# A change to a kernel

A Trainium2 kernel in raw Bass. Each change is traced through the code before it is run; then its result is given, and at the end why.

## The inputs

From the reference program:

~~~python
kernel_name = 'mk_dlrm_tower_d1_rec_r8_d0b268'
~~~

The reference program's inputs, by name, type and shape:

~~~text
dense_ctx: float32 [512, 16]
ids: int32 [512, 39]
tbl_0: float32 [125000, 16]
tbl_1: float32 [1250, 16]
tbl_2: float32 [1000, 16]
tbl_3: float32 [125000, 16]
tbl_4: float32 [1000, 16]
tbl_5: float32 [1250, 16]
tbl_6: float32 [1250, 16]
tbl_7: float32 [125000, 16]
tbl_8: float32 [1000, 16]
tbl_9: float32 [125000, 16]
tbl_10: float32 [1000, 16]
tbl_11: float32 [12500, 16]
tbl_12: float32 [1000, 16]
tbl_13: float32 [1000, 16]
tbl_14: float32 [12500, 16]
tbl_15: float32 [12500, 16]
tbl_16: float32 [125000, 16]
tbl_17: float32 [12500, 16]
tbl_18: float32 [12500, 16]
tbl_19: float32 [1000, 16]
tbl_20: float32 [125000, 16]
tbl_21: float32 [1000, 16]
tbl_22: float32 [125000, 16]
tbl_23: float32 [125000, 16]
tbl_24: float32 [1000, 16]
tbl_25: float32 [1000, 16]
tbl_26: float32 [1000, 16]
tbl_27: float32 [12500, 16]
tbl_28: float32 [125000, 16]
tbl_29: float32 [12500, 16]
tbl_30: float32 [1000, 16]
tbl_31: float32 [1000, 16]
tbl_32: float32 [12500, 16]
tbl_33: float32 [1250, 16]
tbl_34: float32 [125000, 16]
tbl_35: float32 [12500, 16]
tbl_36: float32 [125000, 16]
tbl_37: float32 [1250, 16]
tbl_38: float32 [1250, 16]
W_top1: float32 [272, 512]
b_top1: float32 [512]
W_top2: float32 [512, 256]
b_top2: float32 [256]
W_top3: float32 [256, 1]
L0_rec_W0: float32 [1521, 128]
L0_rec_W1: float32 [4992, 128]
~~~

## The kernel

This version passes the check below. Lines that stand in the diff are not repeated here, as marked.

~~~python
from contextlib import ExitStack
# ... lines 2 to 68 stand in the diff
        eye_bf = sb("eye_bf", [128, 128], BF16)
        same_sb = sb("same_sb", [128, CHUNK])
        pair_w = sb("pair_w", [ROWS, PASSES, MAPS])
        mirror_w = sb("mirror_w", [ROWS, PASSES, MAPS])
        pair_hi = sb("pair_hi", [ROWS, PASSES, MAPS], F32R)
        pair_lo = sb("pair_lo", [ROWS, PASSES, MAPS], F32R)
# ... lines 75 to 89 stand in the diff
        prod_lo = [sb(f"prod_lo{i}", [ROWS, UNIT], F32R) for i in range(BUFFERS)]
# ... lines 91 to 154 stand in the diff
            sp.dma_start(rot_f32[:, :], rotations).then_inc(consts_in, 16)
            sp.dma_start(eye_sb[:, :], eye).then_inc(consts_in, 16)
            sp.dma_start(same_sb[:, :], same_row).then_inc(consts_in, 16)
            full = (PASSES - 1) * ROWS
            for dst, src in ((pair_w, W0_pairs), (mirror_w, W0_mirror)):
                sp.dma_start(dst[:, 0:PASSES - 1, :],
                             src[0:full, :].rearrange("(t p) o -> p t o", p=ROWS)).then_inc(pairs_in, 16)
                sp.dma_start(dst[0:LAST_ROWS, PASSES - 1, :], src[full:full + LAST_ROWS, :]).then_inc(pairs_in, 16)
            sp.dma_start(w1_sb[:, :, :], W1.rearrange("(m n) o -> n m o", n=MAPS)).then_inc(w1_in, 16)
            sp.dma_start(wt1[:, :, :], W_top1[0:2 * MAPS, :].rearrange("(k p) h -> p k h", p=128)).then_inc(top_in, 16)
            sp.dma_start(wt1_dense[:, :], W_top1[2 * MAPS:2 * MAPS + DENSE, :]).then_inc(top_in, 16)
            sp.dma_start(wt2[:, :, :], W_top2.rearrange("(k p) h -> p k h", p=128)).then_inc(top_in, 16)
            sp.dma_start(wt3[:, :], W_top3).then_inc(top_in, 16)
# ... lines 168 to 403 stand in the diff
    from concourse.bass_utils import run_bass_kernel_spmd
    field = np.arange(ROWS) % FIELDS
    distance = np.arange(ROWS) // FIELDS
    shifts = [0 * distance] + [PER_PASS * k + distance for k in range(PASSES)]
    rotations = np.concatenate([(field[:, None] == (field + s)[None, :] % FIELDS) for s in shifts], axis=1)
    eye = np.eye(128, dtype=np.float32)
    same_row = (np.arange(128)[:, None] // DIM == np.arange(CHUNK)[None, :])
    W0 = np.asarray(inputs["L0_rec_W0"]).reshape(FIELDS, FIELDS, MAPS)
    m = np.tile(np.arange(FIELDS), SHIFTS)
    n = (m + np.repeat(np.arange(SHIFTS), FIELDS)) % FIELDS
    arrays = {
        "ids": np.asarray(inputs["ids"]),
        **{f"tbl_{f}": np.asarray(inputs[f"tbl_{f}"]) for f in range(FIELDS)},
        "W0_pairs": np.ascontiguousarray(W0[m, n]),
        "W0_mirror": np.ascontiguousarray(W0[n, m]),
        "W1": np.asarray(inputs["L0_rec_W1"]),
        "dense_t": np.ascontiguousarray(np.asarray(inputs["dense_ctx"]).T),
        "W_top1": np.asarray(inputs["W_top1"]),
        "W_top2": np.asarray(inputs["W_top2"]),
        **{name: np.ascontiguousarray(np.asarray(inputs[name]).reshape(-1, 128).T)
           for name in ("b_top1", "b_top2", "W_top3")},
        "rotations": rotations.astype(np.float32),
        "eye": eye,
        "same_row": same_row.astype(np.float32),
    }
    nc = bacc.Bacc("TRN2", target_bir_lowering=False, num_devices=1)
    ap = {name: nc.dram_tensor(name, a.shape, mybir.dt.from_np(a.dtype), kind="ExternalInput").ap()
          for name, a in arrays.items()}
    out = nc.dram_tensor("out", (BATCH, 1), F32, kind="ExternalOutput").ap()
    build(nc, ap["ids"], [ap[f"tbl_{f}"] for f in range(FIELDS)], ap["W0_pairs"], ap["W0_mirror"], ap["W1"],
          ap["dense_t"], ap["W_top1"], ap["b_top1"], ap["W_top2"], ap["b_top2"], ap["W_top3"],
          ap["rotations"], ap["eye"], ap["same_row"], out)
    result = run_bass_kernel_spmd(nc, [arrays], core_ids=[0])
    return result.results[0]["out"]
~~~

## The check

Each version is built for the chip and then run in the instruction-level simulator with its race detector on. The run must end, and the outputs must be finite and agree with the reference within bounds. A version can fail by a data race, a semaphore race, a deadlock, NaN or inf, wrong values, a read of memory that it has not written, or a refusal by the build. The simulator fills memory that was never written with NaN and refuses most reads of bytes that still belong to an earlier tile.

## Change 1, to the kernel above

~~~diff
--- before.py
+++ after.py
@@ -2,67 +2,94 @@
 import concourse.bass as bass
 from concourse import mybir
 F32 = mybir.dt.float32
+F32R = mybir.dt.float32r
 BF16 = mybir.dt.bfloat16
-F32R = mybir.dt.float32r
 I32 = mybir.dt.int32
 ALU = mybir.AluOpType
 ACT = mybir.ActivationFunctionType
 BATCH, FIELDS, DIM, MAPS = 512, 39, 16, 128
 DENSE, HID1, HID2 = 16, 512, 256
+H1, H2 = HID1 // 128, HID2 // 128
 TILE = 128
-TURNS, HALVES = 2, 2
-TURN_ROWS = HALVES * TILE
+TILES = BATCH // TILE
 SHIFTS = FIELDS // 2 + 1
 PER_PASS = 3
 ROWS = PER_PASS * FIELDS
 PASSES = -(-SHIFTS // PER_PASS)
 LAST_ROWS = (SHIFTS - PER_PASS * (PASSES - 1)) * FIELDS
 UNITS = 4
-UNIT = TILE // UNITS * DIM
-UNIT_D = DIM // UNITS
+UNIT_B = TILE // UNITS
+UNIT = UNIT_B * DIM
+PART_D = DIM // UNITS
 CHUNK = 128 // DIM
-CHUNKS = TILE // CHUNK
-UNIT_CHUNKS = CHUNKS // UNITS
+UNIT_CHUNKS = UNIT_B // CHUNK
 AUG = FIELDS + 1
 SPLIT = ()
 LAG = 4
 BUFFERS = LAG + 1
-def turn_steps():
-    steps = []
-    for p in range(HALVES):
-        steps.append(("parts", p, 0, 0))
-        passes = [(u, k) for u in range(UNITS) for k in range(PASSES)]
-        waiting = []
-        for i in range(len(passes) + LAG):
-            if i < len(passes):
-                steps.append(("rotate", p, *passes[i]))
-            if waiting:
-                steps += waiting.pop(0)
-            if i >= LAG:
-                u, k = passes[i - LAG]
-                steps.append(("contract", p, u, k))
-                if k == PASSES - 1:
-                    own = range(u * UNIT_CHUNKS, (u + 1) * UNIT_CHUNKS)
-                    waiting = [[]] + [[("turn", p, c, 0)] * (c in own) + [("gram", p, c - 1, 0)] * (c - 1 in own)
-                                      for c in [*own, own[-1] + 1]]
-        steps += sum(waiting, [])
-    return steps
-STEPS = turn_steps()
-LAYER2, OUTPUT = ("layer2", 0, 0, 0), ("y", 0, 0, 0)
-HIDDEN = [("hidden", 0, i, 0) for i in range(HID1 // 128 + HID2 // 128)]
-def numbered(*which):
-    return {s: n for n, s in enumerate(s for s in STEPS if any(w(*s) for w in which))}
+SPLIT_AT = (30, 24, 21)
+SUM_GROUP = 3
+SUM_FROM = 8
+def finish_steps(t):
+    return ([("sum", t, m, 0) for m in range(0, FIELDS, SUM_GROUP)]
+            + [("hidden", t, k, 0) for k in range(H1 + H2)] + [("y", t, 0, 0)])
+def schedule():
+    steps = [("split", 0, 0, 0)] + [("parts", 0, g, 0) for g in range(UNITS)]
+    later = []
+    passes = [(u, k) for u in range(UNITS) for k in range(PASSES)]
+    finish = []
+    todo = [(t, i) for t in range(TILES) for i in range(len(passes))]
+    for at in range(len(todo) + LAG):
+        if at < len(todo):
+            t, i = todo[at]
+            if t and i == 0:
+                while at and prepared < t:
+                    steps += [("split", t, 0, 0)] + [("parts", t, g, 0) for g in range(UNITS)]
+                    prepared = t
+            elif t + 1 < TILES and i == SPLIT_AT[t]:
+                steps.append(("split", t + 1, 0, 0))
+            elif t + 1 < TILES and i == SPLIT_AT[t] + 2:
+                steps += [("parts", t + 1, g, 0) for g in range(UNITS)]
+                prepared = t + 1
+            if at == 0:
+                prepared = 0
+            steps.append(("rotate", t, *passes[i]))
+            if t and i == SUM_FROM:
+                finish = finish_steps(t - 1)
+            if finish:
+                steps.append(finish.pop(0))
+        if later:
+            steps += later.pop(0)
+        if at >= LAG:
+            t, i = todo[at - LAG]
+            u, k = passes[i]
+            steps.append(("contract", t, u, k))
+            if k == PASSES - 1:
+                own = range(u * UNIT_CHUNKS, (u + 1) * UNIT_CHUNKS)
+                later = [[]] + [[("turn", t, c, 0)] * (c in own) + [("gram", t, c - 1, 0)] * (c - 1 in own)
+                                for c in [*own, own[-1] + 1]]
+    return steps + finish + sum(later, []) + finish_steps(TILES - 1)
+STEPS = schedule()
+class Fills:
+    def __init__(self, banks):
+        self.banks, self.number, self.of, self.before, self.last = banks, {}, {}, {}, {}
+    def add(self, step, bank):
+        self.before[step] = self.last.get(bank)
+        self.last[bank] = self.number[step] = len(self.number)
+        self.of[step] = self.banks[bank]
+    def up_to(self, step):
+        return self.number[step] + 1
 def build(nc, ids, tables, W0_pairs, W0_mirror, W1, dense_t, W_top1, b_top1, W_top2, b_top2, W_top3,
           rotations, eye, same_row, out):
     ctx = ExitStack()
     with ctx:
         def sb(name, shape, dt=F32):
             return ctx.enter_context(nc.sbuf_tensor(name, shape, dt))
-        def ring(name, n=2):
+        def banks(name, n):
             return [ctx.enter_context(nc.psum_tensor(f"{name}{i}", [128, 512], F32)) for i in range(n)]
         def sem(name):
             return ctx.enter_context(nc.semaphore(name))
-        ids_sb = sb("ids_sb", [TILE, TURNS * HALVES, FIELDS], I32)
+        ids_sb = sb("ids_sb", [TILE, TILES, FIELDS], I32)
         rot_f32 = sb("rot_f32", [ROWS, (1 + PASSES) * ROWS])
         rot = sb("rot", [ROWS, 1 + PASSES, ROWS], BF16)
         eye_sb = sb("eye_sb", [128, 128])
@@ -75,15 +102,15 @@
         w1_sb = sb("w1_sb", [MAPS, FIELDS, MAPS])
         wt1 = sb("wt1", [128, 2, HID1])
         wt1_dense = sb("wt1_dense", [DENSE, HID1])
-        wt2 = sb("wt2", [128, HID1 // 128, HID2])
-        wt3 = sb("wt3", [128, HID2 // 128])
-        bt1 = sb("bt1", [128, HID1 // 128])
-        bt2 = sb("bt2", [128, HID2 // 128])
+        wt2 = sb("wt2", [128, H1, HID2])
+        wt3 = sb("wt3", [128, H2])
+        bt1 = sb("bt1", [128, H1])
+        bt2 = sb("bt2", [128, H2])
         dense_sb = sb("dense_sb", [DENSE, BATCH])
-        emb = [sb(f"emb{p}", [TILE, FIELDS, DIM]) for p in range(HALVES)]
+        emb = [sb(f"emb{i}", [TILE, FIELDS, DIM]) for i in range(2)]
         rest = sb("rest", [TILE, FIELDS, DIM])
         parts = sb("parts", [TILE, DIM, ROWS], BF16)
-        parts_t = sb("parts_t", [ROWS, TILE, DIM], BF16)
+        parts_t = [sb(f"parts_t{i}", [ROWS, TILE, DIM], BF16) for i in range(2)]
         left = sb("left", [ROWS, TILE * DIM])
         prod = [sb(f"prod{i}", [ROWS, UNIT]) for i in range(BUFFERS)]
         prod_hi = [sb(f"prod_hi{i}", [ROWS, UNIT], F32R) for i in range(BUFFERS)]
@@ -91,64 +118,65 @@
         x1 = sb("x1", [MAPS, TILE * DIM])
         turned = [sb(f"turned{i}", [128, MAPS + FIELDS]) for i in range(2)]
         blocks = [sb(f"blocks{i}", [128, CHUNK, AUG]) for i in range(2)]
-        gram = sb("gram", [MAPS, AUG, TURN_ROWS])
-        z2 = sb("z2", [MAPS, TURN_ROWS])
-        h1 = sb("h1", [128, HID1 // 128, TURN_ROWS])
-        h2 = sb("h2", [128, HID2 // 128, TURN_ROWS])
+        gram = [sb(f"gram{i}", [MAPS, AUG, TILE]) for i in range(2)]
+        z2 = sb("z2", [MAPS, TILE])
+        h1 = sb("h1", [128, H1, TILE])
+        h2 = sb("h2", [128, H2, TILE])
         y_sb = sb("y_sb", [1, BATCH])
-        ring_b = ring("ring_b")
-        ring_t = ring("ring_t")
-        ring_x = ring("ring_x")
-        ring_g = ring("ring_g")
-        fill_b = numbered(lambda kind, *_: kind == "rotate")
-        fill_t = {}
-        for kind, p, i, k in STEPS:
-            if kind == "parts":
-                fill_t |= {("parts", p, u, 0): len(fill_t) + u for u in range(UNITS)}
-            if (kind == "rotate" and k == 0) or kind == "turn":
-                fill_t[kind, p, i, k] = len(fill_t)
-        fill_x = numbered(lambda kind, p, i, k: kind == "contract" and k == PASSES - 1)
-        fill_x |= {s: len(fill_x) + i for i, s in enumerate(HIDDEN)}
-        fill_g = numbered(lambda kind, *_: kind == "gram")
-        fill_g |= {LAYER2: len(fill_g), OUTPUT: len(fill_g) + 1}
-        block_no = numbered(lambda kind, *_: kind == "turn")
-        split_no = numbered(lambda kind, p, i, k: kind == "rotate" and k in SPLIT)
-        ids_in = sem("ids_in")
-        consts_in = sem("consts_in")
-        pairs_in = sem("pairs_in")
-        w1_in = sem("w1_in")
-        top_in = sem("top_in")
-        out_done = sem("out_done")
-        gathered = [sem(f"gathered{p}") for p in range(HALVES)]
-        emb_free = sem("emb_free")
-        split_step = sem("split_step")
+        factors = Fills(banks("factors", 2))
+        turns = Fills(banks("turns", 2))
+        sums = Fills(banks("sums", 2))
+        grams = Fills(banks("grams", 1))
+        tops = Fills(banks("tops", 1))
+        remainders, diagonals = {}, {}
+        unit_bank = 0
+        for s in STEPS:
+            kind, t, i, k = s
+            if kind == "rotate":
+                factors.add(s, len(factors.number) % 2)
+                if k in SPLIT:
+                    remainders[s] = len(remainders)
+            if kind == "turn":
+                diagonals[s] = len(diagonals)
+            if kind in ("parts", "turn") or (kind == "rotate" and k == 0):
+                turns.add(s, len(turns.number) % 2)
+            if kind == "contract" and k == 0:
+                unit_bank = 1 - unit_bank
+                sums.add(s, unit_bank)
+            if kind == "hidden":
+                over = t == TILES - 1
+                sums.add(s, i % 2 if over else 1 - unit_bank)
+            if kind == "gram":
+                grams.add(s, 0)
+            if (kind == "sum" and i == 0) or kind == "y":
+                tops.add(s, 0)
+        ids_in, consts_in, pairs_in = sem("ids_in"), sem("consts_in"), sem("pairs_in")
+        w1_in, top_in, out_written = sem("w1_in"), sem("top_in"), sem("out_written")
+        TOP_IN = 7 * 16
+        gathered = [sem(f"gathered{i}") for i in range(2)]
+        emb_read = sem("emb_read")
+        own_step = sem("own_step")
         parts_ready = sem("parts_ready")
         consts_ready = sem("consts_ready")
         pair_w_ready = sem("pair_w_ready")
+        factors_full, factors_out = sem("factors_full"), sem("factors_out")
+        turns_full, turns_out = sem("turns_full"), sem("turns_out")
+        sums_full, sums_out = sem("sums_full"), sem("sums_out")
+        grams_full, grams_out = sem("grams_full"), sem("grams_out")
+        tops_full, tops_out = sem("tops_full"), sem("tops_out")
         hi_ready = sem("hi_ready")
         lo_ready = sem("lo_ready")
         blocks_ready = sem("blocks_ready")
-        b_full, b_done = sem("b_full"), sem("b_done")
-        t_full, t_done = sem("t_full"), sem("t_done")
-        x_full, x_done = sem("x_full"), sem("x_done")
-        g_full, g_done = sem("g_full"), sem("g_done")
-        FREE = 2
         block = ctx.enter_context(nc.Block())
-        def is_free(fills, h, step):
-            return h * len(fills) + (fills[step] + 1)
-        def is_full(fills, h, step):
-            return h * len(fills) + (fills[step] + 1)
-        def is_out(fills, h, step):
-            return h * len(fills) + (fills[step] + 1 + FREE)
-        def bank(banks, fills, step):
-            return banks[fills[step] % 2]
         def unit(step):
             return slice(step[2] * UNIT, (step[2] + 1) * UNIT)
         def pass_rows(k):
             return slice(0, ROWS if k < PASSES - 1 else LAST_ROWS)
         def buffer(buffers, step):
-            return buffers[(step[2] * PASSES + step[3]) % BUFFERS]
-        assert all(len(f) % 2 == 0 for f in (fill_b, fill_t, fill_x, fill_g))
+            _, t, u, k = step
+            return buffers[((t * UNITS + u) * PASSES + k) % BUFFERS]
+        def batch_rows(t):
+            return slice(t * TILE, (t + 1) * TILE)
         @block.sync
         def _(sp):
             sp.dma_start(ids_sb[:, :, :], ids.rearrange("(t p) f -> p t f", p=TILE)).then_inc(ids_in, 16)
@@ -168,236 +196,222 @@
             sp.dma_start(bt1[:, :], b_top1).then_inc(top_in, 16)
             sp.dma_start(bt2[:, :], b_top2).then_inc(top_in, 16)
             sp.dma_start(dense_sb[:, :], dense_t).then_inc(top_in, 16)
-            sp.wait_ge(g_done, TURNS * len(fill_g) + FREE)
-            sp.dma_start(out.rearrange("b one -> one b"), y_sb[:, :]).then_inc(out_done, 16)
-            sp.wait_ge(out_done, 16)
+            sp.wait_ge(tops_out, len(tops.number))
+            sp.dma_start(out.rearrange("b one -> one b"), y_sb[:, :]).then_inc(out_written, 16)
+            sp.wait_ge(out_written, 16)
         @block.gpsimd
         def _(pool):
             pool.wait_ge(ids_in, 16)
-            for t in range(TURNS * HALVES):
-                if t >= HALVES:
-                    pool.wait_ge(emb_free, t - HALVES + 1)
+            for t in range(TILES):
+                if t >= 2:
+                    pool.wait_ge(emb_read, t - 1)
                 for f in range(FIELDS):
                     nc.gpsimd.indirect_dma_start(
-                        emb[t % HALVES][:, f, :], None, tables[f],
-                        bass.IndirectOffsetOnAxis(ap=ids_sb[:, t, f:f + 1], axis=0)).then_inc(gathered[t % HALVES], 16)
+                        emb[t % 2][:, f, :], None, tables[f],
+                        bass.IndirectOffsetOnAxis(ap=ids_sb[:, t, f:f + 1], axis=0)).then_inc(gathered[t % 2], 16)
         @block.vector
         def _(dve):
-            steps = 0
-            def step(ins):
-                nonlocal steps
-                steps += 1
-                ins.then_inc(split_step, 1)
-                dve.wait_ge(split_step, steps)
-            dve.sem_inc(b_done, FREE)
+            own = 0
+            def then_wait(ins):
+                nonlocal own
+                own += 1
+                ins.then_inc(own_step, 1)
+                dve.wait_ge(own_step, own)
             dve.wait_ge(consts_in, 48)
             nc.vector.tensor_copy(rot[:, :, :], rot_f32[:, :].rearrange("p (k q) -> p k q", q=ROWS)).then_inc(consts_ready, 1)
             nc.vector.tensor_copy(eye_bf[:, :], eye_sb[:, :]).then_inc(consts_ready, 1)
             for buf in blocks:
                 nc.vector.tensor_copy(buf[:, :, FIELDS:AUG].rearrange("p c one -> p (c one)"), same_sb[:, :]).then_inc(consts_ready, 1)
             dve.wait_ge(pairs_in, 64)
-            nc.vector.tensor_tensor(pair_w[:, 1:PASSES - 1, :], pair_w[:, 1:PASSES - 1, :],
-                                    mirror_w[:, 1:PASSES - 1, :], ALU.add).then_inc(pair_w_ready, 1)
-            nc.vector.tensor_tensor(pair_w[0:LAST_ROWS, PASSES - 1, :], pair_w[0:LAST_ROWS, PASSES - 1, :],
-                                    mirror_w[0:LAST_ROWS, PASSES - 1, :], ALU.add).then_inc(pair_w_ready, 1)
-            step(nc.vector.tensor_tensor(pair_w[:, 0, :], pair_w[:, 0, :], mirror_w[:, 0, :], ALU.add))
-            step(nc.vector.tensor_scalar(pair_w[0:FIELDS, 0, :], pair_w[0:FIELDS, 0, :], 0.5, None, ALU.mult))
-            for k in SPLIT:
+            for k in range(PASSES):
                 rows = pass_rows(k)
-                step(nc.vector.tensor_copy(pair_hi[rows, k, :], pair_w[rows, k, :]))
-                nc.vector.tensor_tensor(pair_lo[rows, k, :], pair_w[rows, k, :], pair_hi[rows, k, :].bitcast(F32),
-                                        ALU.subtract).then_inc(pair_w_ready, 1)
-            E_STEPS = 3
-            def split_embeddings(h, p):
-                dve.wait_ge(gathered[p], (h + 1) * (16 * FIELDS))
-                first = steps + p * E_STEPS
+                then_wait(nc.vector.tensor_tensor(pair_w[rows, k, :], pair_w[rows, k, :], mirror_w[rows, k, :], ALU.add))
+                if k == 0:
+                    then_wait(nc.vector.tensor_scalar(pair_w[0:FIELDS, 0, :], pair_w[0:FIELDS, 0, :], 0.5, None, ALU.mult))
+                if k in SPLIT:
+                    then_wait(nc.vector.tensor_copy(pair_hi[rows, k, :], pair_w[rows, k, :]))
+                    then_wait(nc.vector.tensor_tensor(pair_lo[rows, k, :], pair_w[rows, k, :],
+                                                      pair_hi[rows, k, :].bitcast(F32), ALU.subtract))
+            dve.sem_inc(pair_w_ready, 1)
+            def split_embeddings(t):
+                source = emb[t % 2][:, :, :]
                 high, mid, low = (parts[:, :, i * FIELDS:(i + 1) * FIELDS].rearrange("b d m -> b m d")
                                   for i in range(3))
-                nc.vector.tensor_copy(high, emb[p][:, :, :]).then_inc(split_step, 1)
-                dve.wait_ge(split_step, h * (E_STEPS * HALVES) + (first + 1))
-                nc.vector.tensor_tensor(rest[:, :, :], emb[p][:, :, :], high, ALU.subtract).then_inc(split_step, 1)
-                dve.wait_ge(split_step, h * (E_STEPS * HALVES) + (first + 2))
-                nc.vector.tensor_copy(mid, rest[:, :, :]).then_inc(split_step, 1)
-                dve.wait_ge(split_step, h * (E_STEPS * HALVES) + (first + 3))
-                dve.sem_inc(emb_free, 1)
+                dve.wait_ge(gathered[t % 2], (t // 2 + 1) * 16 * FIELDS)
+                then_wait(nc.vector.tensor_copy(high, source))
+                then_wait(nc.vector.tensor_tensor(rest[:, :, :], source, high, ALU.subtract))
+                dve.sem_inc(emb_read, 1)
+                then_wait(nc.vector.tensor_copy(mid, rest[:, :, :]))
                 nc.vector.tensor_tensor(low, rest[:, :, :], mid, ALU.subtract).then_inc(parts_ready, 1)
-            def multiply_pairs(h, step):
-                _, p, u, k = step
+            def multiply_pairs(s):
+                _, t, u, k = s
                 rows = pass_rows(k)
                 if k == 0:
-                    dve.wait_ge(t_done, is_out(fill_t, h, step))
-                dve.wait_ge(b_full, is_full(fill_b, h, step))
-                nc.vector.tensor_tensor(buffer(prod, step)[rows, :], left[rows, unit(step)],
-                                        bank(ring_b, fill_b, step)[rows, :], ALU.mult).then_inc(b_done, 1)
-            def take_remainder(h, step):
-                rows = pass_rows(step[3])
-                dve.wait_ge(hi_ready, is_full(split_no, h, step))
-                nc.vector.tensor_tensor(buffer(prod_lo, step)[rows, :], buffer(prod, step)[rows, :],
-                                        buffer(prod_hi, step)[rows, :].bitcast(F32), ALU.subtract).then_inc(lo_ready, 1)
-            with dve.Fori(0, TURNS) as h:
-                to_split = []
-                for s in STEPS:
-                    kind, p, i, k = s
-                    if kind == "parts":
-                        split_embeddings(h, p)
-                    if kind == "rotate":
-                        multiply_pairs(h, s)
-                        if k in SPLIT:
-                            to_split.append(s)
-                    if to_split and (to_split[0] != s or kind != "rotate"):
-                        take_remainder(h, to_split.pop(0))
-                    if kind == "turn":
-                        dve.wait_ge(t_done, is_out(fill_t, h, s))
-                        fields = turned[i % 2][:, MAPS:MAPS + FIELDS]
-                        nc.vector.tensor_tensor(blocks[i % 2][:, :, 0:FIELDS],
-                                                fields.unsqueeze(1).to_broadcast([128, CHUNK, FIELDS]),
-                                                same_sb[:, :].unsqueeze(2).to_broadcast([128, CHUNK, FIELDS]),
-                                                ALU.mult).then_inc(blocks_ready, 1)
+                    dve.wait_ge(turns_out, turns.up_to(s))
+                dve.wait_ge(factors_full, factors.up_to(s))
+                nc.vector.tensor_tensor(buffer(prod, s)[rows, :], left[rows, unit(s)],
+                                        factors.of[s][rows, :], ALU.mult).then_inc(factors_out, 1)
+            def take_remainder(s):
+                rows = pass_rows(s[3])
+                dve.wait_ge(hi_ready, remainders[s] + 1)
+                nc.vector.tensor_tensor(buffer(prod_lo, s)[rows, :], buffer(prod, s)[rows, :],
+                                        buffer(prod_hi, s)[rows, :].bitcast(F32), ALU.subtract).then_inc(lo_ready, 1)
+            def spread_fields(s):
+                c = s[2]
+                dve.wait_ge(turns_out, turns.up_to(s))
+                fields = turned[c % 2][:, MAPS:MAPS + FIELDS]
+                nc.vector.tensor_tensor(blocks[c % 2][:, :, 0:FIELDS],
+                                        fields.unsqueeze(1).to_broadcast([128, CHUNK, FIELDS]),
+                                        same_sb[:, :].unsqueeze(2).to_broadcast([128, CHUNK, FIELDS]),
+                                        ALU.mult).then_inc(blocks_ready, 1)
+            rotations_done = [s for s in STEPS if s[0] == "rotate"]
+            product = None
+            for s in STEPS:
+                kind, t, i, k = s
+                if kind == "split":
+                    split_embeddings(t)
+                if kind == "rotate":
+                    multiply_pairs(s)
+                    if product:
+                        take_remainder(product)
+                    product = s if k in SPLIT else None
+                    if product and s == rotations_done[-1]:
+                        take_remainder(product)
+                if kind == "turn":
+                    spread_fields(s)
         @block.scalar
         def _(act):
-            act.sem_inc(t_done, FREE)
-            act.sem_inc(x_done, FREE)
-            act.sem_inc(g_done, FREE)
-            with act.Fori(0, TURNS) as h:
-                for s in STEPS:
-                    kind, p, i, k = s
-                    if kind == "parts":
-                        for u in range(UNITS):
-                            part = (kind, p, u, 0)
-                            act.wait_ge(t_full, is_full(fill_t, h, part))
-                            nc.scalar.copy(parts_t[:, :, u * UNIT_D:(u + 1) * UNIT_D].rearrange("q b d -> q d b"),
-                                           bank(ring_t, fill_t, part)[0:ROWS, 0:UNIT_D * TILE // 2].bitcast(BF16).rearrange(
-                                               "q (d b) -> q d b", b=TILE)).then_inc(t_done, 1)
-                    if kind == "rotate" and k == 0:
-                        act.wait_ge(t_full, is_full(fill_t, h, s))
-                        nc.scalar.copy(left[:, unit(s)], bank(ring_t, fill_t, s)[0:ROWS, :]).then_inc(t_done, 1)
-                    if kind == "rotate" and k in SPLIT:
-                        act.wait_ge(b_done, is_out(fill_b, h, s))
-                        nc.scalar.copy(buffer(prod_hi, s)[pass_rows(k), :], buffer(prod, s)[pass_rows(k), :]).then_inc(hi_ready, 1)
-                    if kind == "contract" and k == PASSES - 1:
-                        act.wait_ge(x_full, is_full(fill_x, h, s))
-                        nc.scalar.copy(x1[:, unit(s)], bank(ring_x, fill_x, s)[:, :]).then_inc(x_done, 1)
-                    if kind == "turn":
-                        act.wait_ge(t_full, is_full(fill_t, h, s))
-                        nc.scalar.copy(turned[i % 2][:, :], bank(ring_t, fill_t, s)[:, 0:MAPS + FIELDS]).then_inc(t_done, 1)
-                    if kind == "gram":
-                        act.wait_ge(g_full, is_full(fill_g, h, s))
-                        at = p * TILE + i * CHUNK
-                        nc.scalar.copy(gram[:, :, at:at + CHUNK],
-                                       bank(ring_g, fill_g, s)[:, 0:CHUNK * AUG].rearrange(
-                                           "n (b m) -> n m b", m=AUG)).then_inc(g_done, 1)
-                act.wait_ge(g_full, is_full(fill_g, h, LAYER2))
-                nc.scalar.copy(z2[:, :], bank(ring_g, fill_g, LAYER2)[:, 0:TURN_ROWS]).then_inc(g_done, 1)
-                act.wait_ge(top_in, 7 * 16)
-                for n, s in enumerate(HIDDEN):
-                    one = n < HID1 // 128
-                    k = n if one else n - HID1 // 128
-                    act.wait_ge(x_full, is_full(fill_x, h, s))
-                    nc.scalar.activation((h1 if one else h2)[:, k, :], bank(ring_x, fill_x, s)[:, 0:TURN_ROWS],
-                                         ACT.Relu, bias=(bt1 if one else bt2)[:, k:k + 1]).then_inc(x_done, 1)
-                act.wait_ge(g_full, is_full(fill_g, h, OUTPUT))
-                nc.scalar.copy(y_sb[:, bass.ds(h * TURN_ROWS, TURN_ROWS)],
-                               bank(ring_g, fill_g, OUTPUT)[0:1, 0:TURN_ROWS]).then_inc(g_done, 1)
+            for s in STEPS:
+                kind, t, i, k = s
+                if kind == "parts":
+                    act.wait_ge(turns_full, turns.up_to(s))
+                    nc.scalar.copy(parts_t[t % 2][:, :, i * PART_D:(i + 1) * PART_D].rearrange("q b d -> q d b"),
+                                   turns.of[s][0:ROWS, 0:PART_D * TILE // 2].bitcast(BF16).rearrange(
+                                       "q (d b) -> q d b", b=TILE)).then_inc(turns_out, 1)
+                if kind == "rotate" and k == 0:
+                    act.wait_ge(turns_full, turns.up_to(s))
+                    nc.scalar.copy(left[:, unit(s)], turns.of[s][0:ROWS, :]).then_inc(turns_out, 1)
+                if kind == "rotate" and k in SPLIT:
+                    act.wait_ge(factors_out, factors.up_to(s))
+                    nc.scalar.copy(buffer(prod_hi, s)[pass_rows(k), :], buffer(prod, s)[pass_rows(k), :]).then_inc(hi_ready, 1)
+                if kind == "contract" and k == PASSES - 1:
+                    first = (kind, t, i, 0)
+                    act.wait_ge(sums_full, sums.up_to(first))
+                    nc.scalar.copy(x1[:, unit(s)], sums.of[first][:, :]).then_inc(sums_out, 1)
+                if kind == "turn":
+                    act.wait_ge(turns_full, turns.up_to(s))
+                    nc.scalar.copy(turned[i % 2][:, :], turns.of[s][:, 0:MAPS + FIELDS]).then_inc(turns_out, 1)
+                if kind == "gram":
+                    act.wait_ge(grams_full, grams.up_to(s))
+                    nc.scalar.copy(gram[t % 2][:, :, i * CHUNK:(i + 1) * CHUNK],
+                                   grams.of[s][:, 0:CHUNK * AUG].rearrange("n (b m) -> n m b", m=AUG)).then_inc(grams_out, 1)
+                if kind == "sum" and i + SUM_GROUP >= FIELDS:
+                    first = (kind, t, 0, 0)
+                    act.wait_ge(tops_full, tops.up_to(first))
+                    nc.scalar.copy(z2[:, :], tops.of[first][:, 0:TILE]).then_inc(tops_out, 1)
+                if kind == "hidden":
+                    h, bias, n = (h1, bt1, i) if i < H1 else (h2, bt2, i - H1)
+                    act.wait_ge(top_in, TOP_IN)
+                    act.wait_ge(sums_full, sums.up_to(s))
+                    nc.scalar.activation(h[:, n, :], sums.of[s][:, 0:TILE], ACT.Relu, bias=bias[:, n:n + 1]).then_inc(sums_out, 1)
+                if kind == "y":
+                    act.wait_ge(tops_full, tops.up_to(s))
+                    nc.scalar.copy(y_sb[:, batch_rows(t)], tops.of[s][0:1, 0:TILE]).then_inc(tops_out, 1)
         @block.tensor
         def _(pe):
             mm = nc.tensor.matmul
-            def transpose_parts(h, p):
-                pe.wait_ge(parts_ready, h * HALVES + (p + 1))
-                for u in range(UNITS):
-                    part = ("parts", p, u, 0)
-                    pe.wait_ge(t_done, is_free(fill_t, h, part))
-                    dst = bank(ring_t, fill_t, part)[0:ROWS, 0:UNIT_D * TILE // 2].bitcast(BF16)
-                    for i in range(UNIT_D):
-                        last = nc.tensor.transpose(dst[:, i * TILE:(i + 1) * TILE], parts[:, u * UNIT_D + i, :], eye_bf[:, :])
-                    last.then_inc(t_full, 1)
-            def rotate(h, s):
-                _, p, u, k = s
-                moving = parts_t[:, u * TILE // UNITS:(u + 1) * TILE // UNITS, :].rearrange("q b d -> q (b d)")
+            def wait_free(fills, out_sem, s):
+                if fills.before[s] is not None:
+                    pe.wait_ge(out_sem, fills.before[s] + 1)
+            def transpose_parts(s):
+                _, t, g, _ = s
+                pe.wait_ge(parts_ready, t + 1)
+                wait_free(turns, turns_out, s)
+                dst = turns.of[s][0:ROWS, 0:PART_D * TILE // 2].bitcast(BF16)
+                for i in range(PART_D):
+                    last = nc.tensor.transpose(dst[:, i * TILE:(i + 1) * TILE], parts[:, g * PART_D + i, :], eye_bf[:, :])
+                last.then_inc(turns_full, 1)
+            def rotate(s):
+                _, t, u, k = s
+                moving = parts_t[t % 2][:, u * UNIT_B:(u + 1) * UNIT_B, :].rearrange("q b d -> q (b d)")
                 if k == 0:
-                    if u == 0:
-                        pe.wait_ge(t_done, is_out(fill_t, h, ("parts", p, UNITS - 1, 0)))
-                    pe.wait_ge(t_done, is_free(fill_t, h, s))
-                    mm(bank(ring_t, fill_t, s)[0:ROWS, :], rot[:, 0, :], moving, start=True, stop=True).then_inc(t_full, 1)
-                pe.wait_ge(b_done, is_free(fill_b, h, s))
-                mm(bank(ring_b, fill_b, s)[0:ROWS, :], rot[:, 1 + k, :], moving, start=True, stop=True).then_inc(b_full, 1)
-            def contract(h, s):
-                _, p, u, k = s
-                rows, source = pass_rows(k), ("rotate", p, u, k)
-                acc = bank(ring_x, fill_x, ("contract", p, u, PASSES - 1))[:, :]
+                    pe.wait_ge(turns_out, turns.up_to(("parts", t, UNITS - 1, 0)))
+                    wait_free(turns, turns_out, s)
+                    mm(turns.of[s][0:ROWS, :], rot[:, 0, :], moving, start=True, stop=True).then_inc(turns_full, 1)
+                wait_free(factors, factors_out, s)
+                mm(factors.of[s][0:ROWS, :], rot[:, 1 + k, :], moving, start=True, stop=True).then_inc(factors_full, 1)
+            def contract(s):
+                _, t, u, k = s
+                rows, source, first = pass_rows(k), ("rotate", t, u, k), ("contract", t, u, 0)
                 if k == 0:
-                    pe.wait_ge(x_done, is_free(fill_x, h, ("contract", p, u, PASSES - 1)))
+                    wait_free(sums, sums_out, first)
                 if k in SPLIT:
-                    pe.wait_ge(lo_ready, is_full(split_no, h, source))
+                    pe.wait_ge(lo_ready, remainders[source] + 1)
                     hi, lo = buffer(prod_hi, source)[rows, :], buffer(prod_lo, source)[rows, :]
                     terms = [(pair_hi[rows, k, :], hi), (pair_lo[rows, k, :], hi), (pair_hi[rows, k, :], lo)]
                 else:
-                    pe.wait_ge(b_done, is_out(fill_b, h, source))
+                    pe.wait_ge(factors_out, factors.up_to(source))
                     terms = [(pair_w[rows, k, :], buffer(prod, source)[rows, :])]
                 for n, (weights, moving) in enumerate(terms):
-                    last = mm(acc, weights, moving, start=(k == 0 and n == 0),
+                    last = mm(sums.of[first][:, :], weights, moving, start=(k == 0 and n == 0),
                               stop=(k == PASSES - 1 and n == len(terms) - 1))
                 if k == PASSES - 1:
-                    last.then_inc(x_full, 1)
-            def turn_over(h, s):
-                _, p, c, _ = s
+                    last.then_inc(sums_full, 1)
+            def turn_over(s):
+                _, t, c, _ = s
                 cols = slice(c * CHUNK * DIM, (c + 1) * CHUNK * DIM)
-                pe.wait_ge(t_done, is_free(fill_t, h, s))
-                both = bank(ring_t, fill_t, s)
-                nc.tensor.transpose(both[:, MAPS:MAPS + ROWS], left[:, cols], eye_sb[0:ROWS, 0:ROWS])
+                wait_free(turns, turns_out, s)
+                nc.tensor.transpose(turns.of[s][:, MAPS:MAPS + ROWS], left[:, cols], eye_sb[0:ROWS, 0:ROWS])
                 if c % UNIT_CHUNKS == 0:
-                    pe.wait_ge(x_done, is_out(fill_x, h, ("contract", p, c // UNIT_CHUNKS, PASSES - 1)))
-                nc.tensor.transpose(both[:, 0:MAPS], x1[:, cols], eye_sb[:, :]).then_inc(t_full, 1)
-            def gram_block(h, s):
-                _, p, c, _ = s
-                source = ("turn", p, c, 0)
-                pe.wait_ge(g_done, is_free(fill_g, h, s))
-                pe.wait_ge(blocks_ready, is_full(block_no, h, source))
-                mm(bank(ring_g, fill_g, s)[:, 0:CHUNK * AUG], turned[c % 2][:, 0:MAPS],
-                   blocks[c % 2][:, :, :].rearrange("p b m -> p (b m)"), start=True, stop=True).then_inc(g_full, 1)
+                    pe.wait_ge(sums_out, sums.up_to(("contract", t, c // UNIT_CHUNKS, 0)))
+                nc.tensor.transpose(turns.of[s][:, 0:MAPS], x1[:, cols], eye_sb[:, :]).then_inc(turns_full, 1)
+            def gram_block(s):
+                _, t, c, _ = s
+                wait_free(grams, grams_out, s)
+                pe.wait_ge(blocks_ready, diagonals["turn", t, c, 0] + 1)
+                mm(grams.of[s][:, 0:CHUNK * AUG], turned[c % 2][:, 0:MAPS],
+                   blocks[c % 2][:, :, :].rearrange("p b m -> p (b m)"), start=True, stop=True).then_inc(grams_full, 1)
+            def layer2(s):
+                _, t, m0, _ = s
+                acc = tops.of["sum", t, 0, 0][:, 0:TILE]
+                if m0 == 0:
+                    wait_free(tops, tops_out, s)
+                    pe.wait_ge(w1_in, 16)
+                    pe.wait_ge(grams_out, grams.up_to(("gram", t, UNITS * UNIT_CHUNKS - 1, 0)))
+                for m in range(m0, min(m0 + SUM_GROUP, FIELDS)):
+                    last = mm(acc, w1_sb[:, m, :], gram[t % 2][:, m, :], start=(m == 0), stop=(m == FIELDS - 1))
+                if m == FIELDS - 1:
+                    last.then_inc(tops_full, 1)
+            def hidden(s):
+                _, t, i, _ = s
+                wait_free(sums, sums_out, s)
+                acc = sums.of[s][:, 0:TILE]
+                if i < H1:
+                    cols = slice(i * 128, (i + 1) * 128)
+                    pe.wait_ge(top_in, TOP_IN)
+                    mm(acc, wt1[:, 0, cols], gram[t % 2][:, FIELDS, :], start=True, stop=False)
+                    mm(acc, wt1_dense[:, cols], dense_sb[:, batch_rows(t)], start=False, stop=False)
+                    pe.wait_ge(tops_out, tops.up_to(("sum", t, 0, 0)))
+                    mm(acc, wt1[:, 1, cols], z2[:, :], start=False, stop=True).then_inc(sums_full, 1)
+                else:
+                    pe.wait_ge(sums_out, sums.up_to(("hidden", t, H1 - 1, 0)))
+                    for j in range(H1):
+                        last = mm(acc, wt2[:, j, (i - H1) * 128:(i - H1 + 1) * 128], h1[:, j, :], start=(j == 0), stop=(j == H1 - 1))
+                    last.then_inc(sums_full, 1)
+            def output(s):
+                t = s[1]
+                wait_free(tops, tops_out, s)
+                pe.wait_ge(sums_out, sums.up_to(("hidden", t, H1 + H2 - 1, 0)))
+                for j in range(H2):
+                    last = mm(tops.of[s][0:1, 0:TILE], wt3[:, j:j + 1], h2[:, j, :], start=(j == 0), stop=(j == H2 - 1))
+                last.then_inc(tops_full, 1)
             pe.wait_ge(consts_ready, 4)
-            pe.wait_ge(pair_w_ready, 2 + len(SPLIT))
-            with pe.Fori(0, TURNS) as h:
-                for s in STEPS:
-                    kind, p, *_ = s
-                    if kind == "parts":
-                        transpose_parts(h, p)
-                    if kind == "rotate":
-                        rotate(h, s)
-                    if kind == "contract":
-                        contract(h, s)
-                    if kind == "turn":
-                        turn_over(h, s)
-                    if kind == "gram":
-                        gram_block(h, s)
-                pe.wait_ge(w1_in, 16)
-                pe.wait_ge(g_done, is_out(fill_g, h, ("gram", HALVES - 1, CHUNKS - 1, 0)))
-                acc = bank(ring_g, fill_g, LAYER2)[:, 0:TURN_ROWS]
-                for m in range(FIELDS):
-                    last = mm(acc, w1_sb[:, m, :], gram[:, m, :], start=(m == 0), stop=(m == FIELDS - 1))
-                last.then_inc(g_full, 1)
-                pe.wait_ge(top_in, 7 * 16)
-                pe.wait_ge(g_done, is_out(fill_g, h, LAYER2))
-                for k in range(HID1 // 128):
-                    cols = slice(k * 128, (k + 1) * 128)
-                    pe.wait_ge(x_done, is_free(fill_x, h, HIDDEN[k]))
-                    acc = bank(ring_x, fill_x, HIDDEN[k])[:, 0:TURN_ROWS]
-                    mm(acc, wt1[:, 0, cols], gram[:, FIELDS, :], start=True, stop=False)
-                    mm(acc, wt1[:, 1, cols], z2[:, :], start=False, stop=False)
-                    mm(acc, wt1_dense[:, cols], dense_sb[:, bass.ds(h * TURN_ROWS, TURN_ROWS)], start=False,
-                       stop=True).then_inc(x_full, 1)
-                pe.wait_ge(x_done, is_out(fill_x, h, HIDDEN[HID1 // 128 - 1]))
-                for k in range(HID2 // 128):
-                    pe.wait_ge(x_done, is_free(fill_x, h, HIDDEN[HID1 // 128 + k]))
-                    acc = bank(ring_x, fill_x, HIDDEN[HID1 // 128 + k])[:, 0:TURN_ROWS]
-                    for j in range(HID1 // 128):
-                        last = mm(acc, wt2[:, j, k * 128:(k + 1) * 128], h1[:, j, :], start=(j == 0), stop=(j == HID1 // 128 - 1))
-                    last.then_inc(x_full, 1)
-                pe.wait_ge(x_done, is_out(fill_x, h, HIDDEN[-1]))
-                pe.wait_ge(g_done, is_free(fill_g, h, OUTPUT))
-                for j in range(HID2 // 128):
-                    last = mm(bank(ring_g, fill_g, OUTPUT)[0:1, 0:TURN_ROWS], wt3[:, j:j + 1], h2[:, j, :],
-                              start=(j == 0), stop=(j == HID2 // 128 - 1))
-                last.then_inc(g_full, 1)
+            pe.wait_ge(pair_w_ready, 1)
+            do = {"parts": transpose_parts, "rotate": rotate, "contract": contract, "turn": turn_over,
+                  "gram": gram_block, "sum": layer2, "hidden": hidden, "y": output}
+            for s in STEPS:
+                if s[0] in do:
+                    do[s[0]](s)
 def kernel(**inputs):
     import numpy as np
     import concourse.bacc as bacc
~~~

### Trace

1. The diff, hunk by hunk.
 - Constants and schedule: `TILES` = 4, `UNIT_B` = 32, `PART_D` = 4, `UNIT_CHUNKS` = 4. `turn_steps` becomes `schedule`, covering all four tiles, with finish steps for the previous tile placed among the rotations. `Fills` numbers PSUM fills.
 - SBUF: two `parts_t`; two `gram` of 128 rows; smaller `z2`, `h1`, `h2`.
 - PSUM: `factors` 2, `turns` 2, `sums` 2, `grams` 1, `tops` 1.
 - Semaphores: a full/out pair per group, plus `own_step`, `emb_read` and `out_written`; the FREE offsets and `Fori` loops go.
 - Sync: the output waits on `tops_out`. Pool: the same gathers.
 - Vector: `split_embeddings(t)`, and pair weights for every pass in one loop.
 - Scalar: drains in STEPS order, including `sum`, `hidden` and `y`.
 - Tensor: the same order, with new `layer2`, `hidden` and `output`.

2. Space. PSUM uses 2+2+2+1+1 = 8 banks of 2 KiB, exactly what exists. In SBUF, `parts_t` adds 4096 bytes, `gram` stays at 40960, and `z2`, `h1`, `h2` shrink by 512+2048+1024 = 3584. The net growth is 512 bytes. The total is about 171 KB per partition, below 208 KiB. Space closes.

3. Weight preparation. For every k, `then_wait` increments `own_step` and waits before `dve.sem_inc(pair_w_ready, 1)`. PE waits for 1. The halving at k = 0 follows a completed add. `pairs_in` reaches 64 from four DMAs, and `TOP_IN` = 112 matches seven. Closed.

4. Gathers. Tile 2 overwrites `emb[0]` after `emb_read` >= 1, which comes after both reads of `emb[0]` have completed. `gathered[0]` needs 624 for tile 0 and 1248 for tile 2, each the full count so far. Closed.

5. Is `parts` overwritten while PE still transposes it? `SPLIT_AT[0]` is 30 but i stops at 27, so tile 1 is prepared by the `while` at t = 1, i = 0. By then DVE has run `multiply_pairs` for tile 0, whose `dve.wait_ge(turns_out, turns.up_to(s))` follows the drains of all four parts fills. The transposes are finished. `parts_t[1]` is not the buffer that tile 0's rotations read. Closed.

6. `turned` and `blocks`. The schedule places gram c-2 before turn c on PE. The Trainium skill (tensor engine) states that MATMULs complete in program order, so `turns_full` of turn c implies that gram c-2 has finished reading. ACT and then DVE overwrite only after that. Closed.

7. The tail of tile 0 against `finish_steps(0)`. There are 28 passes per tile. The contract (0, 3, 6) is todo index 27 and is emitted at `at` = 31, which is tile 1, i = 3. `later` is then set to six lists for `own` = 12..15. They are popped from the next trip on:
 - at 32: empty
 - at 33: turn 12
 - at 34: turn 13, gram 12
 - at 35: turn 14, gram 13
 - at 36: turn 15, gram 14
 - at 37: gram 15
 The next replacement of `later` is at 38, so no entry is lost.

8. When does the first `sum` come? `SUM_FROM` = 8 gives `if t and i == SUM_FROM: finish = finish_steps(t - 1)` at t = 1, i = 8, which is `at` = 28+8 = 36. In that same trip `steps.append(finish.pop(0))` runs before `steps += later.pop(0)`. The order at 36 is therefore rotate (1, 1, 1), sum (0, 0), turn 15, gram 14, contract; gram 15 arrives at 37.

9. Does `layer2` wait for something not yet issued? With m0 = 0 it runs `pe.wait_ge(grams_out, grams.up_to(("gram", t, UNITS * UNIT_CHUNKS - 1, 0)))`. The index is 4*4-1 = 15. Gram fills of tile 0 are numbered 0..15, so the wait is for 16. The grams PE has issued before it are 0..13, so `grams_full` is at most 14. `grams_out` is incremented only by ACT's gram copy, each after `act.wait_ge(grams_full, grams.up_to(s))`, so it is at most 14.

10. Can any other engine supply the missing two? `grams_full` is incremented only by `gram_block` on PE, and grams 14 and 15 stand behind the stalled wait in PE's own stream. `do[s[0]](s)` issues steps strictly in order. ACT's first `sum` step has no wait because `i + SUM_GROUP >= FIELDS` is false at i = 0, but ACT then needs `turns_full` for turn 15, also from PE. DVE stops likewise. This is a cycle on every schedule.

11. The `sums` numbering, briefly. A contract fill is numbered at k = 0 but becomes full at k = 6. In tile 1, units 0, 1 and 2 have numbers 4, 5 and 6. Hidden 0 comes at i = 21, inside unit 2, and takes number 7. After it `sums_full` is 6+1 = 7, while ACT waits for `up_to` = 8. PE at hidden 1 shares bank 0 with hidden 0 and waits for `sums_out` >= 8, which stands at 6. That would be a second deadlock, later than the first.

12. Anything before `at` = 36? For tile 0, sums fills are numbers 0..3 with no hidden steps between, so their counts agree. `wait_free` with `before` None skips only the first use of each bank. A `left` unit of tile 1 is written by ACT after PE's contracts of tile 0 on that unit have waited on `factors_out`; tile 0's late turns 12..15 read unit 3, while tile 1 has rewritten only units 0 and 1. `x1` behaves likewise: its unit 0 is next written at the contract at `at` = 38. No earlier fault appears.

13. Weighing: the forecast is a hang. PE stops at the first `sum` step of tile 0, waiting for `grams_out` >= 16 while grams 14 and 15 are queued behind that wait. It is certain and comes before the `sums` numbering fault, which is itself a deadlock.

Verdict before the run: it deadlocks (chance of passing: 2 in 100).

### Result

The version deadlocked.

~~~text
DeadlockException: Deadlock detected!
simulate(): machine quiescent with 41 timeline(s) still parked — deadlock:
  core 0 I-1070: parked on SemWait { wait: SyncWait { sync_type: semaphore, id: 115, ant_name: Some("turns_full"), wait_mode: sem_ge_imm, wait_value: Some(30), wait_reg: None }, receive_overhead_ns: 8 }
  core 0 I-1714: parked on SemWait { wait: SyncWait { sync_type: semaphore, id: 120, ant_name: Some("grams_out"), wait_mode: sem_ge_imm, wait_value: Some(16), wait_reg: None }, receive_overhead_ns: 29 }
[cut]
~~~

## Trying a fix

Steps 8 to 10 found the stall: `grams_out` at 16 is the first `sum`, and `turns_full` at 30 is ACT at turn 15, numbered 29. Sums must start at i = 10, after gram 15; step 11's `sums` slip is mended by numbering contract fills at completion.

~~~diff
--- before.py
+++ after.py
@@ -30,5 +30,5 @@
 SPLIT_AT = (30, 24, 21)
 SUM_GROUP = 3
-SUM_FROM = 8
+SUM_FROM = 10
 def finish_steps(t):
     return ([("sum", t, m, 0) for m in range(0, FIELDS, SUM_GROUP)]
@@ -143,5 +143,6 @@
             if kind == "contract" and k == 0:
                 unit_bank = 1 - unit_bank
-                sums.add(s, unit_bank)
+            if kind == "contract" and k == PASSES - 1:
+                sums.add((kind, t, i, 0), unit_bank)
             if kind == "hidden":
                 over = t == TILES - 1
~~~

Gram 15 is emitted at trip 37 and the first sum at 38. Numbering units at k = 6 matches PE's and ACT's order; hidden fills take the other bank, so `before` is unchanged. Of 20 finish steps, 18 fit before the tile ends; hidden 5 and y spill over, before the next finish list. Buffers and waits still follow step order. An unseen race is the remaining risk, a small one. Chance of passing: 91 in 100.

The patched version passed the check.

The run confirms both edits together; it tested neither alone, and the patched version was not run on a chip. The patch cures the fault and starts the finish steps two trips later, so hidden 5 and y of tiles 0 and 1 spill into the next tile's rotations, and those of tile 2 follow the last contract of tile 3. Popping `later` before `finish` would allow a start at 9. "hidden fills take the other bank" fails for tile 3, which uses `i % 2`, with no unit open by then. `before` still stands for the same earlier fill, but the number it holds can change: for hidden 3 of tile 0, unit 2 of tile 1 goes from 6 to 8.

## Why change 1 failed

The rule comes from the code: a wait cannot be met by work queued behind it on its own engine. The old kernel was protected because its `LAYER2` matmuls followed the whole STEPS loop. A chip would hang too (not run), since each engine has one instruction stream, as the Trainium skill's architecture page says.

For the second fault, a count stands for a fill only if fills are numbered in the order in which they become full. The old `fill_x` numbered contracts at `k == PASSES - 1`, with the hidden fills after all of them.

The trace in hindsight. The forecast was right. Step 9 decided it, resting on the order found in steps 7 and 8, and step 10 held as well: the result shows both parked waits. The second fault, in step 11, was never reached in the failing version and was not run alone: hidden 0 takes sums number 7 when only six earlier fills are full, because unit 2 was numbered 6 at k = 0 and fills only at k = 6. The patched version does not have it: it numbers a unit at `k == PASSES - 1`, the contract that raises `sums_full`.

To carry over. When work for one tile is interleaved into the next tile's schedule, list the merged order for the consuming engine and check, for each of its waits, that every counted fill which needs work from that same engine has that work issued before the wait, including the lagged tail. Number the fills that share a count in the order in which they become full.
